# A change to a kernel

A Trainium2 kernel in raw Bass. Each change is traced through the code before it is run; then its result is given, and at the end why.

## The kernel

This version passes the check below. Parts that the changes do not touch are left out, as marked.

~~~python
from contextlib import ExitStack
import numpy as np
import concourse.bass as bass
from concourse import mybir
F32 = mybir.dt.float32
F32R = mybir.dt.float32r
BF16 = mybir.dt.bfloat16
I32 = mybir.dt.int32
U32 = mybir.dt.uint32
ALU = mybir.AluOpType
ACT = mybir.ActivationFunctionType
X_AXIS = mybir.AxisListType.X
P = 128
B, S, C = 8, 256, 128
NT = B * S // P
TPB = S // P
H, HD = 16, 64
HALF = HD // 2
LAT = 64
NG = 4
HPG = H // NG
NP = H // 2
NI = 2 * NG
E, FF = 8, 512
FB = FF // P
TOP_K = 2
NR = NT + E - 2
B1W = E * FF // P
BW = B1W + E * C // P
LN_EPS = 1e-5
NEG = -1e30
SW = P + S
def host_constants():
    f = np.float32
    inv = (f(1.0) / f(10000.0) ** (np.arange(0, HD, 2, dtype=f) / f(HD))).astype(f)
    ang = np.arange(S, dtype=f)[None, :] * np.tile(inv, HPG)[:, None]
# ... lines 37 to 49 left out
def wait(eng, s, v):
    if not isinstance(v, int) or v > 0:
        eng.wait_ge(s, v)
def build(nc, x, wqT, w_down, w_downT, w_kupT, w_vup, woT, gate_w, gate_b, w1, b1, w2, b2,
          c_rot, c_ident, c_mask, c_before, c_expert, c_excl, c_incl, c_tile, out):
    with ExitStack() as ctx:
        def sb(name, shape, dt=F32):
            return ctx.enter_context(nc.sbuf_tensor(name, shape, dt))
        def sem(name):
            return ctx.enter_context(nc.semaphore(name))
        bank = [ctx.enter_context(nc.psum_tensor(f"bank{i}", [P, 512], F32)) for i in range(8)]
        s_bank, t_bank, j_bank, o_bank, y_bank = bank[0:2], bank[2:4], bank[4:6], bank[6], bank[7]
        sorted_x = nc.dram_tensor("sorted_x", [NR * P, C], F32).ap()
        sorted_g = nc.dram_tensor("sorted_g", [NR * P, C], F32).ap()
        ident = sb("ident", [P, P])
        mask = sb("mask", [P, SW])
        x_sb = sb("x_sb", [P, NT, C])
        xn = sb("xn", [P, NT, C])
        gate = xn
        xnT_h = sb("xnT_h", [P, NT * P], F32R)
        xnT_l = sb("xnT_l", [P, NT * P], F32R)
        rot = sb("rot", [P, 2, 2 * S])
# ... lines 72 to 76 left out
        lat_all = sb("lat_all", [P, 2, NT, LAT], F32R)
# ... lines 78 to 83 left out
        b2_sb = sb("b2_sb", [3, E * C], BF16)
        rot_out = sb("rot_out", [P, 2, 2, 2 * S])
        staged = sb("staged", [P, 2, 2, 2, S])
        qk_sb = sb("qk_sb", [P, 2, NP, S])
        masked = sb("masked", [P, 2, SW])
        negmax = sb("negmax", [P, 2, 2])
        rowsum = sb("rowsum", [P, 2, 2])
        rden = sb("rden", [P, 2, 2])
        pexp = sb("pexp", [P, 2, SW])
        probs = sb("probs", [P, 2, SW])
        probsT = sb("probsT", [P, 2, 2, SW], F32R)
        lat = sb("lat", [P, 2, 2, 3 * LAT], F32R)
        ctxT = sb("ctxT", [P, NP, S])
        y_keep = sb("y_keep", [P, 4, C])
        gated = sb("gated", [P, 2, C])
        res = sb("res", [P, 2, C])
        def start_tensors():
            with ExitStack() as ph:
                t = {}
                for name, shape, dt in (
                        ("wq_in", [P, H * HD], F32), ("wdn", [LAT, C], F32), ("wdnT", [C, LAT], F32),
                        ("wdnT_h", [C, LAT], F32R), ("wdnT_l", [C, LAT], F32R),
                        ("wkup", [LAT, H * HD], F32), ("wv_sb", [P, NP, LAT], F32), ("wo_sb", [P, NP, C], F32),
                        ("gw", [C, E], F32), ("gw_h", [C, E], F32R), ("gw_l", [C, E], F32R), ("gb", [P, E], F32),
                        ("cex", [P, NT, E], F32), ("cexcl", [P, E, E], F32), ("cincl", [P, E, E], F32),
                        ("ctile", [1, NR, E], F32), ("cbef", [P, P], F32), ("cbef16", [P, P], BF16),
                        ("halfneg", [P, NT], F32), ("zeros", [P, C], F32),
                        ("st6", [P, NT, 6], F32), ("mv", [P, NT, 2], F32), ("veps", [P, NT], F32),
                        ("rstd", [P, NT], F32), ("lg", [P, NT, E], F32), ("top", [P, NT, E], F32),
                        ("topi", [P, NT, E], U32), ("topf", [P, NT, 2], F32), ("estar", [P, NT], F32),
                        ("hot", [P, NT, E], F32), ("hot16", [P, NT, E], BF16), ("cnt_i", [P, E], I32),
                        ("tiles_i", [P, E], I32), ("tiles_f", [P, E], F32), ("prod", [P, 2, E, E], F32),
                        ("excl", [P, E], F32), ("incl", [P, E], F32), ("base", [P, E], F32),
                        ("rank", [P, NT, E], F32), ("rank2", [P, NT, E], F32), ("posf", [P, NT], F32),
                        ("cmp", [1, NR, E], F32), ("tef", [1, NR], F32),
                        ("bias_in", [P, BW], F32), ("bias_rest", [P, 2, BW], F32), ("bias_parts", [P, 3, BW], BF16)):
                    t[name] = ph.enter_context(nc.sbuf_tensor(name, shape, dt))
                return t
        T = start_tensors()
# ... lines 123 to 163 left out
        proj_done = sem("proj_done")
        rope_done = sem("rope_done")
        staged_ready = sem("staged_ready")
        qk_in = [sem(f"qk_in{i}") for i in range(NG)]
        scores_done = sem("scores_done")
        masked_ready = sem("masked_ready")
        exp_done = sem("exp_done")
        rden_ready = sem("rden_ready")
        probs_ready = sem("probs_ready")
# ... lines 173 to 175 left out
        pv_done = sem("pv_done")
        ctx_ready = sem("ctx_ready")
        lat_ready = sem("lat_ready")
        y_done = sem("y_done")
        y_read = sem("y_read")
        res_ready = sem("res_ready")
        out_done = sem("out_done")
# ... lines 183 to 191 left out
        e_done = sem("e_done")
        z_ready = sem("z_ready")
        g_ready = sem("g_ready")
        g_out = sem("g_out")
        g_in = sem("g_in")
        NC_IN = 7
        rows = (slice(0, P), slice(P, SW))
        def program(eng, start, body, experts):
            start()
            body(0, False)
            experts()
            body(1, False)
            with eng.Fori(2, B - 1) as b:
                body(b, False)
            body(B - 1, True)
        def over_tile_pairs(eng, pair):
            pair(0)
            with eng.Fori(1, NR // 2) as m:
                pair(2 * m)
        def early(b):
            return isinstance(b, int) and b < 2
        block = ctx.enter_context(nc.Block())
        @block.sync
        def _(sp):
            def place(b, g):
                sp.wait_ge(staged_ready, NI * b + 2 * g + 2)
                sp.sem_inc(store_turn, 1)
                wait(sp, scores_done, H * b + HPG * (g + 1) - H)
                for hh in range(HPG):
                    for half in range(2):
                        to = HD * (hh % 2) + HALF * half
                        sp.dma_start(qk_sb[to:to + HALF, :, 2 * g + hh // 2, :],
                                     staged[HALF * hh:HALF * (hh + 1), g % 2, half]).then_inc(qk_in[g], 16)
            def start():
                sp.sem_inc(out_done, 16)
                xv = x.rearrange("b (n p) c -> p (b n) c", p=P)
                def rows_in(q):
                    n = slice(q * NT // 4, (q + 1) * NT // 4)
                    sp.dma_start(x_sb[:, n, :], xv[:, n, :]).then_inc(x_in[q], 16)
                rows_in(0)
                sp.dma_start(T["wdn"][:], w_down).then_inc(wk_in, 16)
                sp.dma_start(T["wkup"][:], w_kupT).then_inc(wk_in, 16)
                sp.dma_start(T["wq_in"][:], wqT).then_inc(wq_in, 16)
                sp.dma_start(ident[:], c_ident).then_inc(id_in, 16)
                sp.dma_start(rot[:], c_rot).then_inc(m_in, 16)
                for q in range(1, 4):
                    rows_in(q)
# ... lines 239 to 257 left out
                for i in range(3):
                    sp.dma_start(b1_sb[i:i + 1, :].rearrange("a (p f) -> a p f", f=B1W),
                                 T["bias_parts"][:, i, 0:B1W]).then_inc(fb_spread, 16)
                    sp.dma_start(b2_sb[i:i + 1, :].rearrange("a (p f) -> a p f", p=P),
                                 T["bias_parts"][:, i, B1W:BW]).then_inc(fb_spread, 16)
            def store(b):
                ov = out.rearrange("b (n p) c -> b p n c", p=P)[bass.ds(b, 1)].rearrange("a p n c -> (a p) n c")
                sp.dma_start(ov, res[:]).then_inc(out_done, 16)
            def body(b, last):
                if not last:
                    for g in range(NG):
                        place(b + 1, g)
                if not early(b):
                    sp.wait_ge(res_ready, b - 1)
                    sp.sem_inc(store_turn, 1)
                    store(b)
                if last:
                    for k in range(2):
                        sp.wait_ge(res_ready, B - 1 + k)
                        store(k)
            def experts():
                sp.wait_ge(scattered, 16 * NT)
                def pair(j):
                    for i in range(2):
                        wait(sp, xsT_done, j + i - 1)
                        sp.dma_start(xs[:, i, :], sorted_x[bass.ds((j + i) * P, P), :]).then_inc(xs_in[i], 16)
                over_tile_pairs(sp, pair)
                for q in range(2):
                    n = slice(q * NR // 2, (q + 1) * NR // 2)
                    sp.wait_ge(g_ready, q + 1)
                    sp.dma_start(sorted_g.rearrange("(j p) c -> p j c", p=P)[:, n, :], z[:, n, :]).then_inc(g_out, 16)
            program(sp, start, body, experts)
            sp.wait_ge(out_done, 16 * B + 16)
        @block.gpsimd
        def _(pool):
            def rotated(b, n):
                pool.wait_ge(rope_done, NI * b + n + 1)
                g = n // 2
                if g >= 2:
                    pool.wait_ge(qk_in[g - 2], 128 * b + 128)
                else:
                    wait(pool, qk_in[g + 2], 128 * b)
                pool.tensor_tensor(staged[:, g % 2, :, n % 2, :], rot_out[:, n % 2, :, 0:S], rot_out[:, n % 2, :, S:2 * S],
                                   op=ALU.add).then_inc(staged_ready, 1)
            def scale(b, h):
                pool.wait_ge(rden_ready, H * b + h + 1)
                wait(pool, probsT_done, H * b + h - 1)
                pool.sem_inc(scale_turn, 1)
                for i, c in enumerate(rows):
                    m = pool.tensor_scalar(probs[:, h % 2, c], pexp[:, h % 2, c], rden[:, h % 2, i:i + 1], 1.0,
                                           ALU.mult, ALU.mult)
                m.then_inc(probs_ready, 1)
            def scatter(n):
                if n == 0:
                    pool.wait_ge(zero_out, 16)
                    pool.wait_ge(pos_ready, 1)
                pool.indirect_dma_start(
                    out=sorted_x, out_offset=bass.IndirectOffsetOnAxis(ap=pos[:, n:n + 1], axis=0),
                    in_=xn[:, n, :], in_offset=None).then_inc(scattered, 16)
            def gather(n):
                if n == 0:
                    pool.wait_ge(scattered, 16 * NT)
                    pool.wait_ge(g_out, 32)
                pool.indirect_dma_start(
                    out=gate[:, n, :], out_offset=None, in_=sorted_g,
                    in_offset=bass.IndirectOffsetOnAxis(ap=pos[:, n:n + 1], axis=0)).then_inc(g_in, 16)
            def start():
                pool.memset(T["zeros"][:], 0.0).then_inc(zero_ready, 1)
                pool.memset(mask[:, P:2 * P], 0.0)
                pool.memset(lat[:].bitcast(F32), 0.0)
                pool.memset(T["halfneg"][:], -0.5).then_inc(zero_ready, 1)
                pool.wait_ge(zero_ready, 2)
                for q in range(4):
                    n = slice(q * NT // 4, (q + 1) * NT // 4)
                    pool.wait_ge(var_ready, q + 1)
                    pool.tensor_tensor(T["rstd"][:, n], T["veps"][:, n], T["halfneg"][:, n],
                                       op=ALU.pow).then_inc(rstd_ready, 1)
                    if q < 2:
                        for n in (2 * q, 2 * q + 1):
                            rotated(0, n)
                for n in range(4, NI):
                    rotated(0, n)
            def body(b, last):
                for h in range(H):
                    if not early(b):
                        if h + 1 < H:
                            scale(b, h + 1)
                        elif not last:
                            scale(b + 1, 0)
                    elif h == H - 1 and b == 1:
                        scale(2, 0)
                    if h % 2 == 0 and h > 0 and not last:
                        rotated(b + 1, h // 2 - 1)
                    if early(b) and h >= 4:
                        for n in ((2 * h - 8, 2 * h - 7) if h < 8 else (h,)):
                            (scatter, gather)[b](n)
                if not last:
                    rotated(b + 1, NI - 1)
            program(pool, start, body, lambda: None)
        @block.vector
        def _(dve):
            step = [0]
            def then(ins):
                step[0] += 1
                ins.then_inc(dve_step, 1)
                dve.wait_ge(dve_step, step[0])
            def rotate(b, n):
                dve.wait_ge(proj_done, NI * b + n + 1)
                wait(dve, staged_ready, NI * b + n - 1)
                for r in range(2):
                    m = dve.tensor_tensor(rot_out[:, n % 2, r, :], j_bank[n % 2][:], rot[:, r, :], op=ALU.mult)
                m.then_inc(rope_done, 1)
            def row_max(b, h):
                for i, c in enumerate(rows):
                    t = dve.tensor_tensor_reduce(masked[:, h % 2, c], s_bank[h % 2][:, c], mask[:, c], -1.0, -NEG * 1e8,
                                                 ALU.add, ALU.min, negmax[:, h % 2, i:i + 1])
                t.then_inc(masked_ready, 1)
            def denominators(b, h, ahead=True):
                dve.wait_ge(exp_done, H * b + h + 1)
                if ahead:
                    dve.wait_ge(scores_done, H * b + h + 3)
                dve.reciprocal(rden[:, h % 2, :], rowsum[:, h % 2, :]).then_inc(rden_ready, 1)
            def scale(b, h):
                dve.wait_ge(rden_ready, H * b + h + 1)
                wait(dve, probsT_done, H * b + h - 1)
                for i, c in enumerate(rows):
                    m = dve.tensor_scalar(probs[:, h % 2, c], pexp[:, h % 2, c], rden[:, h % 2, i:i + 1], None, ALU.mult)
                m.then_inc(probs_ready, 1)
            def probs_low(b, h):
                dve.wait_ge(probsT_high, H * b + h + 1)
                dve.tensor_tensor(probsT[:, h % 2, 1, :], t_bank[h % 2][:, 0:SW], probsT[:, h % 2, 0, :].bitcast(F32),
                                  op=ALU.subtract).then_inc(probsT_ready, 1)
            def stats(q):
                dve.wait_ge(x_in[q], 16)
                n4 = range(q * NT // 4, (q + 1) * NT // 4)
                for n in n4:
                    last = dve.bn_stats(T["st6"][:, n, :], x_sb[:, n, :])
                then(last)
                for n in n4:
                    last = dve.bn_aggr(T["mv"][:, n, :], T["st6"][:, n, :])
                then(last)
                n = slice(q * NT // 4, (q + 1) * NT // 4)
                dve.tensor_scalar(T["veps"][:, n], T["mv"][:, n, 1], LN_EPS, None, ALU.add).then_inc(var_ready, 1)
            def normalise(q):
                dve.wait_ge(rstd_ready, q + 1)
                for n in range(q * NT // 4, (q + 1) * NT // 4):
                    dve.tensor_scalar(xn[:, n, :], x_sb[:, n, :], T["mv"][:, n, 0:1], T["rstd"][:, n:n + 1],
                                      ALU.subtract, ALU.mult).then_inc(xn_ready, 1)
            def turned_low(q):
                dve.wait_ge(xT_high, q + 1)
                c = slice(q * 512, (q + 1) * 512)
                dve.tensor_tensor(xnT_l[:, c], bank[q][:], xnT_h[:, c].bitcast(F32), op=ALU.subtract).then_inc(xT_low, 1)
# ... lines 410 to 427 left out
            def route_place():
# ... lines 429 to 446 left out
                then(dve.tensor_reduce(T["tef"][:], T["cmp"][:], X_AXIS, ALU.add))
                dve.tensor_scalar(tile_e[:], T["tef"][:], float(E - 1), None, ALU.min).then_inc(tile_ready, 1)
            def split_biases():
                parts, rest = T["bias_parts"], T["bias_rest"]
# ... lines 451 to 456 left out
            def start():
                def weight_low(n, lo, hi, whole, k):
                    dve.wait_ge(wsplit_high, n + 1)
                    dve.scalar_tensor_tensor(out=lo, in0=whole, scalar=k, in1=hi.bitcast(F32), op0=ALU.mult,
                                             op1=ALU.subtract).then_inc(wsplit_low, 1)
                dve.memset(ones16[:], 1.0).then_inc(hot_ready, 1)
                stats(0)
                normalise(0)
                weight_low(0, wq_l[:], wq_h[:], T["wq_in"][:], HD ** -0.5)
                for q in range(2):
                    dve.wait_ge(wk_high, q + 1)
                    c = slice(q * 512, (q + 1) * 512)
                    dve.tensor_tensor(wk_l[:, c], bank[4 + q][:], wk_h[:, c].bitcast(F32),
                                      op=ALU.subtract).then_inc(wk_low, 1)
                turned_low(0)
                dve.wait_ge(m_in, 48)
                for n in range(2):
                    rotate(0, n)
                for q in range(1, 4):
                    stats(q)
                    normalise(q)
                    for n in (2 * q, 2 * q + 1):
                        rotate(0, n)
                    turned_low(q)
                weight_low(1, T["wdnT_l"][:], T["wdnT_h"][:], T["wdnT"][:], 1.0)
                weight_low(2, T["gw_l"][:], T["gw_h"][:], T["gw"][:], 1.0)
                for q in range(2):
                    dve.wait_ge(lat_high, q + 1)
                    n = slice(q * NT // 2, (q + 1) * NT // 2)
                    dve.tensor_tensor(lat_all[:, 1, n, :], bank[2 + q][:].rearrange("p (n l) -> p n l", l=LAT),
                                      lat_all[:, 0, n, :].bitcast(F32), op=ALU.subtract).then_inc(lat_low, 1)
                dve.wait_ge(zero_ready, 2)
                for h in range(3):
                    dve.wait_ge(scores_done, h + 1)
                    if h == 2:
                        dve.wait_ge(exp_done, 1)
                    row_max(0, h)
                dve.wait_ge(c_in, 16 * NC_IN)
                dve.tensor_copy(T["cbef16"][:], T["cbef"][:]).then_inc(hot_ready, 1)
                denominators(0, 0, ahead=False)
                scale(0, 0)
            def body(b, last):
                for h in range(H):
                    if h + 1 < H:
                        denominators(b, h + 1, ahead=(h + 3 < H or not last))
                    elif not last:
                        denominators(b + 1, 0)
                    if h + 3 < H:
                        row_max(b, h + 3)
                    elif not last:
                        row_max(b + 1, h + 3 - H)
                    if early(b) and (h + 1 < H or b == 0):
                        scale(b + (h + 1) // H, (h + 1) % H)
                    if h == 0:
                        wait(dve, pv_done, H * b)
                        dve.tensor_copy(lat[:, :, :, LAT:2 * LAT],
                                        lat_all[:, :, bass.ds(2 * b, 2), :].bitcast(F32)).then_inc(lat_ready, 1)
                    probs_low(b, h)
                    if h % 2 == 0 and h > 0 and not last:
                        rotate(b + 1, h // 2 - 1)
                    if isinstance(b, int) and b == 0 and h < 4:
                        (route_top, route_index, split_biases, route_place)[h]()
                if not last:
                    rotate(b + 1, NI - 1)
                dve.wait_ge(y_done, b + 1)
                if early(b):
                    dve.tensor_copy(y_keep[:, 2 * b:2 * b + 2, :].rearrange("p n c -> p (n c)"),
                                    y_bank[:, 0:2 * C]).then_inc(y_read, 1)
                else:
                    dve.wait_ge(g_in, 16 * NT)
                    dve.wait_ge(out_done, 16 * b - 16)
                    dve.tensor_tensor(gated[:].rearrange("p n c -> p (n c)"), y_bank[:, 0:2 * C],
                                      gate[:, bass.ds(2 * b, 2), :].rearrange("p n c -> p (n c)"),
                                      op=ALU.mult).then_inc(y_read, 1)
                    dve.wait_ge(y_read, b + 1)
                    dve.tensor_tensor(res[:], gated[:], x_sb[:, bass.ds(2 * b, 2), :], op=ALU.add).then_inc(res_ready, 1)
                if last:
                    for k in range(2):
                        dve.tensor_tensor(y_keep[:, 2 * k:2 * k + 2, :], y_keep[:, 2 * k:2 * k + 2, :],
                                          gate[:, 2 * k:2 * k + 2, :], op=ALU.mult).then_inc(y_read, 1)
                        dve.wait_ge(y_read, B + k + 1)
                        dve.wait_ge(out_done, 16 * (B - 1 + k))
                        dve.tensor_tensor(res[:], y_keep[:, 2 * k:2 * k + 2, :], x_sb[:, 2 * k:2 * k + 2, :],
                                          op=ALU.add).then_inc(res_ready, 1)
            def experts():
                def pair(j):
                    dve.wait_ge(xsT_done, j + 2)
                    wait(dve, h_done, j)
                    dve.tensor_copy(xsT[:].rearrange("p i n -> p (i n)"), bank[0][:, 0:2 * P]).then_inc(xsT_ready, 2)
                    for i in range(2):
                        dve.wait_ge(hidT_done, j + i + 1)
                        wait(dve, e_done, j + i - 1)
                        dve.tensor_copy(hidT[:, i].rearrange("p k n -> p (k n)"), t_bank[i][:]).then_inc(hidT_ready, 1)
                    for i in range(2):
                        dve.wait_ge(e_done, j + i + 1)
                        dve.tensor_scalar(z[:, bass.ds(j + i, 1), :].rearrange("p a c -> p (a c)"), bank[6 + i][:, 0:C],
                                          float(TOP_K), None, ALU.mult).then_inc(z_ready, 1)
                over_tile_pairs(dve, pair)
            program(dve, start, body, experts)
        @block.scalar
        def _(act):
            def exponentials(b, h):
                act.wait_ge(masked_ready, H * b + h + 1)
                wait(act, probs_ready, H * b + h - 1)
                for i, c in enumerate(rows):
                    e = act.activation(pexp[:, h % 2, c], masked[:, h % 2, c], ACT.Exp, bias=negmax[:, h % 2, i:i + 1],
                                       scale=-1.0, accum_out=rowsum[:, h % 2, i:i + 1])
                e.then_inc(exp_done, 1)
            def probs_high(b, h):
                act.wait_ge(probsT_done, H * b + h + 1)
                wait(act, pv_done, H * b + h - 1)
                act.copy(probsT[:, h % 2, 0, :], t_bank[h % 2][:, 0:SW]).then_inc(probsT_high, 1)
            def ctx_out(b, p):
                act.wait_ge(pv_done, H * b + 2 * p + 2)
                if p == 0:
                    wait(act, y_done, b)
                act.copy(ctxT[:, p, :], o_bank[:, 0:S]).then_inc(ctx_ready, 1)
            def start():
                act.wait_ge(wq_in, 16)
                act.mul(wq_h[:], T["wq_in"][:], HD ** -0.5).then_inc(wsplit_high, 1)
                act.wait_ge(wk_done, 1)
                for q in range(2):
                    act.copy(wk_h[:, q * 512:(q + 1) * 512], bank[4 + q][:]).then_inc(wk_high, 1)
                for q in range(4):
                    act.wait_ge(xT_done, q + 1)
                    act.copy(xnT_h[:, q * 512:(q + 1) * 512], bank[q][:]).then_inc(xT_high, 1)
                act.wait_ge(w_in, 48)
                act.copy(T["wdnT_h"][:], T["wdnT"][:]).then_inc(wsplit_high, 1)
                act.wait_ge(c_in, 16 * NC_IN)
                act.copy(T["gw_h"][:], T["gw"][:]).then_inc(wsplit_high, 1)
                act.wait_ge(vo_done, 1)
                for q in range(2):
                    act.copy(vo_sb[:, 4 * q:4 * q + 4, :].rearrange("p n c -> p (n c)"), bank[6 + q][:]).then_inc(vo_ready, 1)
                for q in range(2):
                    act.wait_ge(lat_done, q + 1)
                    n = slice(q * NT // 2, (q + 1) * NT // 2)
                    act.copy(lat_all[:, 0, n, :], bank[2 + q][:].rearrange("p (n l) -> p n l", l=LAT)).then_inc(lat_high, 1)
                for h in range(2):
                    exponentials(0, h)
            def body(b, last):
                for h in range(H):
                    if h + 2 < H:
                        exponentials(b, h + 2)
                    elif not last:
                        exponentials(b + 1, h + 2 - H)
                    probs_high(b, h)
                    if h % 2 == 0 and h > 0:
                        ctx_out(b, h // 2 - 1)
                ctx_out(b, NP - 1)
            def experts():
                def pair(j):
                    for i in range(2):
                        act.wait_ge(h_done, j + i + 1)
                        wait(act, hidT_done, j + i - 1)
                        act.activation(hid[:, i, :], j_bank[i][:], ACT.Gelu).then_inc(hid_ready, 1)
                over_tile_pairs(act, pair)
                for q in range(2):
                    n = slice(q * NR // 2, (q + 1) * NR // 2)
                    act.wait_ge(z_ready, (q + 1) * NR // 2)
                    act.activation(z[:, n, :], z[:, n, :], ACT.Silu).then_inc(g_ready, 1)
            program(act, start, body, experts)
        @block.tensor
        def _(pe):
            def split_matmul(o, lhs, rhs, start=True, stop=True):
                (lh, ll), (rh, rl) = lhs, rhs
                pe.matmul(o, lh, rh, start=start, stop=False)
                pe.matmul(o, lh, rl, start=False, stop=False)
                return pe.matmul(o, ll, rh, start=False, stop=stop)
            def project(b, n):
                g, w = n // 2, ((wq_h, wq_l), (wk_h, wk_l))[n % 2]
                wait(pe, rope_done, NI * b + n - 1)
                for half in range(2):
                    c = slice((2 * g + half) * P, (2 * g + half + 1) * P)
                    m = split_matmul(j_bank[n % 2][:, half * S:(half + 1) * S], [v[:, c] for v in w],
                                     [v[:, bass.ds(b * S, S)] for v in (xnT_h, xnT_l)])
                m.then_inc(proj_done, 1)
            def scores(b, h):
                r, p = slice(HD * (h % 2), HD * (h % 2) + HD), h // 2
                if h % HPG == 0:
                    pe.wait_ge(qk_in[h // HPG], 128 * b + 128)
                wait(pe, masked_ready, H * b + h - 1)
                pe.matmul(s_bank[h % 2][:, 0:P], qk_sb[r, 0, p, 0:P], qk_sb[r, 1, p, 0:P], start=True, stop=True)
                pe.matmul(s_bank[h % 2][:, P:SW], qk_sb[r, 0, p, P:S], qk_sb[r, 1, p, :],
                          start=True, stop=True).then_inc(scores_done, 1)
            def turn(b, h):
                pe.wait_ge(probs_ready, H * b + h + 1)
                wait(pe, probsT_ready, H * b + h - 1)
                for k in range(3):
                    t = pe.transpose(t_bank[h % 2][:, k * P:(k + 1) * P], probs[:, h % 2, k * P:(k + 1) * P], ident[:])
                t.then_inc(probsT_done, 1)
            def values(b, h):
                if h == 0:
                    pe.wait_ge(lat_ready, b + 1)
                if h % 2 == 0:
                    wait(pe, ctx_ready, NP * b + h // 2)
                pe.wait_ge(probsT_ready, H * b + h + 1)
                c = slice(LAT, 3 * LAT) if h % 2 == 0 else slice(0, 2 * LAT)
                split_matmul(o_bank[:, 0:S], [lat[:, k, 0, c] for k in range(2)],
                             [probsT[:, h % 2, k, 0:S] for k in range(2)], start=(h % 2 == 0), stop=False)
                split_matmul(o_bank[:, P:S], [lat[:, k, 1, c] for k in range(2)],
                             [probsT[:, h % 2, k, S:SW] for k in range(2)], start=False,
                             stop=(h % 2 == 1)).then_inc(pv_done, 1)
            def output(b, p):
                if p == 0:
                    wait(pe, y_read, b)
                pe.wait_ge(ctx_ready, NP * b + p + 1)
                for i in range(2):
                    m = pe.matmul(y_bank[:, i * C:(i + 1) * C], ctxT[:, p, i * P:(i + 1) * P], vo_sb[:, p, :],
                                  start=(p == 0 and i == 0), stop=(p == NP - 1), skip_group_check=True)
                if p == NP - 1:
                    m.then_inc(y_done, 1)
# ... lines 668 to 672 left out
            def count_tokens():
                hot16 = T["hot16"]
                pe.wait_ge(hot_ready, 3)
                pe.matmul(y_bank[:, 0:NT * E], T["cbef16"][:], hot16[:].rearrange("p n e -> p (n e)"),
                          start=True, stop=False, skip_group_check=True)
                for n in range(NT - 1):
                    pe.matmul(y_bank[:, (n + 1) * E:NT * E].rearrange("p (n e) -> p n e", e=E), ones16[:],
                              hot16[:, n:n + 1, :].broadcast_to([P, NT - 1 - n, E]),
                              start=False, stop=(n == NT - 2), skip_group_check=True)
                for n in range(NT):
                    m = pe.matmul(y_bank[:, 256:256 + E], ones16[:], hot16[:, n, :], start=False, stop=(n == NT - 1),
                                  skip_group_check=True)
                m.then_inc(cnt_done, 1)
# ... lines 686 to 721 left out
            def body(b, last):
                for h in range(H):
                    if h + 3 < H:
                        scores(b, h + 3)
                    elif not last:
                        scores(b + 1, h + 3 - H)
                    if isinstance(b, int) and b == 0 and h == 0:
                        pe.wait_ge(lat_low, 2)
                    turn(b, h)
                    if h > 0:
                        values(b, h - 1)
                    first = isinstance(b, int) and b == 0
                    if first and h == 2:
                        count_tokens()
                    if first and h == 7:
                        pe.wait_ge(pos_ready, 1)
                        for p in range(3):
                            output(b, p)
                    elif h % 2 and h >= (9 if first else 3):
                        output(b, h // 2 - 1)
                    if h % 2 and not last and h < H - 1:
                        project(b + 1, h // 2)
                values(b, H - 1)
                if not last:
                    project(b + 1, NI - 1)
                output(b, NP - 1)
            def experts():
                pe.wait_ge(fb_spread, 96)
                pe.wait_ge(f_in, 16 * (1 + FB))
                pe.wait_ge(tile_ready, 1)
                pe.wait_ge(masked_ready, H + 3)
                pe.wait_ge(rope_done, 2 * NI)
                pe.wait_ge(y_read, 1)
                def pair(j):
                    e = [pe.value_load(tile_e[0:1, bass.ds(j + i, 1)], min_val=0, max_val=E - 1) for i in range(2)]
                    for i in range(2):
                        wait(pe, xs_in[i], j * 8 + 16)
                        wait(pe, xsT_ready, j)
                        pe.transpose(bank[0][:, i * P:(i + 1) * P], xs[:, i, :], ident[:]).then_inc(xsT_done, 1)
                    for i in range(2):
                        pe.wait_ge(xsT_ready, j + 2)
                        wait(pe, hid_ready, j + i - 1)
                        pe.matmul(j_bank[i][:], ones16[0:3, :], b1_sb[:, bass.ds(e[i] * FF, FF)], start=True, stop=False)
                        pe.matmul(j_bank[i][:], xsT[:, i, :], w1_sb[:, bass.ds(e[i] * FF, FF)],
                                  start=False, stop=True).then_inc(h_done, 1)
                    for i in range(2):
                        pe.wait_ge(hid_ready, j + i + 1)
                        wait(pe, hidT_ready, j + i - 1)
                        for k in range(FB):
                            t = pe.transpose(t_bank[i][:, k * P:(k + 1) * P], hid[:, i, k * P:(k + 1) * P], ident[:])
                        t.then_inc(hidT_done, 1)
                    for i in range(2):
                        pe.wait_ge(hidT_ready, j + i + 1)
                        wait(pe, z_ready, j + i - 1)
                        pe.matmul(bank[6 + i][:, 0:C], ones16[0:3, :], b2_sb[:, bass.ds(e[i] * C, C)], start=True, stop=False)
                        for k in range(FB):
                            m = pe.matmul(bank[6 + i][:, 0:C], hidT[:, i, k, :],
                                          w2_sb[:, k, :, :].rearrange("p e c -> p (e c)")[:, bass.ds(e[i] * C, C)],
                                          start=False, stop=(k == FB - 1))
                        m.then_inc(e_done, 1)
                over_tile_pairs(pe, pair)
                pe.wait_ge(z_ready, NR)
            program(pe, start, body, experts)
def kernel(**inputs):
    import concourse.bacc as bacc
    from concourse.bass_utils import run_bass_kernel_spmd
    g = {k: np.asarray(v) for k, v in inputs.items()}
    by_half = lambda w: w.reshape(NG, HPG, 2, HALF, -1).transpose(4, 0, 2, 1, 3).reshape(w.shape[1], H * HD)
    arrays = {
        "x": g["L0_attn_x"],
        "wqT": by_half(g["L0_attn_wq"]),
        "w_down": g["L0_attn_w_kv_down"],
        "w_downT": g["L0_attn_w_kv_down"].T,
        "w_kupT": by_half(g["L0_attn_w_k_up"]),
        "w_vup": g["L0_attn_w_v_up"].reshape(NP, 2 * HD, LAT).transpose(1, 0, 2),
        "woT": g["L0_attn_wo"].reshape(C, NP, 2 * HD).transpose(2, 1, 0),
        "gate_w": g["L0_ffn_gate_w"],
        "gate_b": g["L0_ffn_gate_b"],
        "w1": g["L0_ffn_w1"],
        "b1": g["L0_ffn_b1"],
        "w2": g["L0_ffn_w2"],
        "b2": g["L0_ffn_b2"],
        **host_constants(),
    }
    arrays = {k: np.ascontiguousarray(v) for k, v in arrays.items()}
    nc = bacc.Bacc("TRN2", target_bir_lowering=False, num_devices=1)
    aps = {k: nc.dram_tensor(f"in_{k}", v.shape, mybir.dt.from_np(v.dtype), kind="ExternalInput").ap()
           for k, v in arrays.items()}
    out = nc.dram_tensor("out", (B, S, C), F32, kind="ExternalOutput").ap()
    build(nc, **aps, out=out)
    r = run_bass_kernel_spmd(nc, [{f"in_{k}": v for k, v in arrays.items()}], core_ids=[0])
    return r.results[0]["out"]
~~~

## The check

Each version is built for the chip and then run in the instruction-level simulator with its race detector on. The run must end, and the outputs must be finite and agree with the reference within bounds. A version can fail by a data race, a semaphore race, a deadlock, NaN or inf, wrong values, a read of memory that it has not written, or a refusal by the build. The simulator fills memory that was never written with NaN and refuses most reads of bytes that still belong to an earlier tile. The race detector takes semaphore waits and drains, with what follows from them, as order. Queue order serves between TensorE's matmuls and transposes, except in the row-tile case below; on another engine it does not order a compute instruction's write after an earlier compute instruction's read, whatever the distance. It also counts as data races, when nothing orders them, two engines on one PSUM bank and 32-partition quadrant, reads included; two matmuls from different row tiles of one tiling mode into one bank and quadrant; and two Pool instructions in which different Q7 cores both read or both write the same 16 partitions, the cores being counted from each operand's start partition. A wait on an engine's compute instruction covers its earlier compute instructions. Most reads of SBUF or PSUM bytes last written under another tensor's name are refused, padding included.

## Change 1, to the kernel above

~~~diff
--- before.py
+++ after.py
@@ -87,14 +87,14 @@
         qk_sb = sb("qk_sb", [P, 2, NP, S])
         masked = sb("masked", [P, 2, SW])
         negmax = sb("negmax", [P, 2, 2])
-        rowsum = sb("rowsum", [P, 2, 2])
-        rden = sb("rden", [P, 2, 2])
-        pexp = sb("pexp", [P, 2, SW])
+        rowsum = sb("rowsum", [P, 4, 2])
+        rden = sb("rden", [P, 4, 2])
+        pexp = sb("pexp", [P, 4, SW])
         probs = sb("probs", [P, 2, SW])
         probsT = sb("probsT", [P, 2, 2, SW], F32R)
         lat = sb("lat", [P, 2, 2, 3 * LAT], F32R)
         ctxT = sb("ctxT", [P, NP, S])
-        y_keep = sb("y_keep", [P, 4, C])
+        y_keep = sb("y_keep", [P, 2, C])
         gated = sb("gated", [P, 2, C])
         res = sb("res", [P, 2, C])
         def start_tensors():
@@ -195,21 +195,28 @@
         g_out = sem("g_out")
         g_in = sem("g_in")
         NC_IN = 7
+        POOL_HEADS = 5
         rows = (slice(0, P), slice(P, SW))
-        def program(eng, start, body, experts):
+        def program(eng, start, body, finish, experts):
             start()
             body(0, False)
+            finish(0)
             experts()
             body(1, False)
             with eng.Fori(2, B - 1) as b:
                 body(b, False)
             body(B - 1, True)
+            finish(B - 1)
         def over_tile_pairs(eng, pair):
             pair(0)
             with eng.Fori(1, NR // 2) as m:
                 pair(2 * m)
-        def early(b):
-            return isinstance(b, int) and b < 2
+        def at(b, *which):
+            return isinstance(b, int) and b in which
+        def after(b, h):
+            return (b, h + 1) if h + 1 < H else (b + 1, 0)
+        def by_pool(b, h):
+            return not at(b, 0, 1) or (b == 0 and h < POOL_HEADS)
         block = ctx.enter_context(nc.Block())
         @block.sync
         def _(sp):
@@ -264,17 +271,22 @@
                 ov = out.rearrange("b (n p) c -> b p n c", p=P)[bass.ds(b, 1)].rearrange("a p n c -> (a p) n c")
                 sp.dma_start(ov, res[:]).then_inc(out_done, 16)
             def body(b, last):
-                if not last:
-                    for g in range(NG):
-                        place(b + 1, g)
-                if not early(b):
+                if not at(b, 0):
+                    place(b, NG - 1)
+                if not at(b, 0, 1):
                     sp.wait_ge(res_ready, b - 1)
                     sp.sem_inc(store_turn, 1)
+                    store(b - 1)
+                if not last:
+                    for g in range(NG - 1):
+                        place(b + 1, g)
+                else:
+                    sp.wait_ge(res_ready, B - 1)
+                    store(0)
+            def finish(b):
+                if b == B - 1:
+                    sp.wait_ge(res_ready, B)
                     store(b)
-                if last:
-                    for k in range(2):
-                        sp.wait_ge(res_ready, B - 1 + k)
-                        store(k)
             def experts():
                 sp.wait_ge(scattered, 16 * NT)
                 def pair(j):
@@ -286,7 +298,7 @@
                     n = slice(q * NR // 2, (q + 1) * NR // 2)
                     sp.wait_ge(g_ready, q + 1)
                     sp.dma_start(sorted_g.rearrange("(j p) c -> p j c", p=P)[:, n, :], z[:, n, :]).then_inc(g_out, 16)
-            program(sp, start, body, experts)
+            program(sp, start, body, finish, experts)
             sp.wait_ge(out_done, 16 * B + 16)
         @block.gpsimd
         def _(pool):
@@ -304,7 +316,7 @@
                 wait(pool, probsT_done, H * b + h - 1)
                 pool.sem_inc(scale_turn, 1)
                 for i, c in enumerate(rows):
-                    m = pool.tensor_scalar(probs[:, h % 2, c], pexp[:, h % 2, c], rden[:, h % 2, i:i + 1], 1.0,
+                    m = pool.tensor_scalar(probs[:, h % 2, c], pexp[:, h % 4, c], rden[:, h % 4, i:i + 1], 1.0,
                                            ALU.mult, ALU.mult)
                 m.then_inc(probs_ready, 1)
             def scatter(n):
@@ -337,23 +349,19 @@
                             rotated(0, n)
                 for n in range(4, NI):
                     rotated(0, n)
+                scale(0, 0)
             def body(b, last):
                 for h in range(H):
-                    if not early(b):
-                        if h + 1 < H:
-                            scale(b, h + 1)
-                        elif not last:
-                            scale(b + 1, 0)
-                    elif h == H - 1 and b == 1:
-                        scale(2, 0)
-                    if h % 2 == 0 and h > 0 and not last:
-                        rotated(b + 1, h // 2 - 1)
-                    if early(b) and h >= 4:
+                    if not (last and h == H - 1) and by_pool(*after(b, h)):
+                        scale(*after(b, h))
+                    if h == 1 and not at(b, 0):
+                        rotated(b, NI - 1)
+                    if h % 2 and h > 1 and not last:
+                        rotated(b + 1, (h - 3) // 2)
+                    if at(b, 0, 1) and h >= 4:
                         for n in ((2 * h - 8, 2 * h - 7) if h < 8 else (h,)):
                             (scatter, gather)[b](n)
-                if not last:
-                    rotated(b + 1, NI - 1)
-            program(pool, start, body, lambda: None)
+            program(pool, start, body, lambda b: None, lambda: None)
         @block.vector
         def _(dve):
             step = [0]
@@ -361,12 +369,13 @@
                 step[0] += 1
                 ins.then_inc(dve_step, 1)
                 dve.wait_ge(dve_step, step[0])
-            def rotate(b, n):
-                dve.wait_ge(proj_done, NI * b + n + 1)
-                wait(dve, staged_ready, NI * b + n - 1)
-                for r in range(2):
-                    m = dve.tensor_tensor(rot_out[:, n % 2, r, :], j_bank[n % 2][:], rot[:, r, :], op=ALU.mult)
-                m.then_inc(rope_done, 1)
+            def rotate(b, n, r):
+                if r == 0:
+                    dve.wait_ge(proj_done, NI * b + n + 1)
+                    wait(dve, staged_ready, NI * b + n - 1)
+                m = dve.tensor_tensor(rot_out[:, n % 2, r, :], j_bank[n % 2][:], rot[:, r, :], op=ALU.mult)
+                if r == 1:
+                    m.then_inc(rope_done, 1)
             def row_max(b, h):
                 for i, c in enumerate(rows):
                     t = dve.tensor_tensor_reduce(masked[:, h % 2, c], s_bank[h % 2][:, c], mask[:, c], -1.0, -NEG * 1e8,
@@ -376,12 +385,14 @@
                 dve.wait_ge(exp_done, H * b + h + 1)
                 if ahead:
                     dve.wait_ge(scores_done, H * b + h + 3)
-                dve.reciprocal(rden[:, h % 2, :], rowsum[:, h % 2, :]).then_inc(rden_ready, 1)
+                dve.reciprocal(rden[:, h % 4, :], rowsum[:, h % 4, :]).then_inc(rden_ready, 1)
             def scale(b, h):
+                if at(b, 0) and h == POOL_HEADS:
+                    dve.wait_ge(probs_ready, h)
                 dve.wait_ge(rden_ready, H * b + h + 1)
                 wait(dve, probsT_done, H * b + h - 1)
                 for i, c in enumerate(rows):
-                    m = dve.tensor_scalar(probs[:, h % 2, c], pexp[:, h % 2, c], rden[:, h % 2, i:i + 1], None, ALU.mult)
+                    m = dve.tensor_scalar(probs[:, h % 2, c], pexp[:, h % 4, c], rden[:, h % 4, i:i + 1], None, ALU.mult)
                 m.then_inc(probs_ready, 1)
             def probs_low(b, h):
                 dve.wait_ge(probsT_high, H * b + h + 1)
@@ -471,12 +482,14 @@
                 turned_low(0)
                 dve.wait_ge(m_in, 48)
                 for n in range(2):
-                    rotate(0, n)
+                    for r in range(2):
+                        rotate(0, n, r)
                 for q in range(1, 4):
                     stats(q)
                     normalise(q)
                     for n in (2 * q, 2 * q + 1):
-                        rotate(0, n)
+                        for r in range(2):
+                            rotate(0, n, r)
                     turned_low(q)
                 weight_low(1, T["wdnT_l"][:], T["wdnT_h"][:], T["wdnT"][:], 1.0)
                 weight_low(2, T["gw_l"][:], T["gw_h"][:], T["gw"][:], 1.0)
@@ -494,50 +507,58 @@
                 dve.wait_ge(c_in, 16 * NC_IN)
                 dve.tensor_copy(T["cbef16"][:], T["cbef"][:]).then_inc(hot_ready, 1)
                 denominators(0, 0, ahead=False)
-                scale(0, 0)
+            def latents(b):
+                wait(dve, pv_done, H * b)
+                dve.tensor_copy(lat[:, :, :, LAT:2 * LAT],
+                                lat_all[:, :, bass.ds(2 * b, 2), :].bitcast(F32)).then_inc(lat_ready, 1)
+            def gate_product(b):
+                dve.wait_ge(y_done, b + 1)
+                dve.wait_ge(g_in, 16 * NT)
+                dve.wait_ge(out_done, 16 * b)
+                dve.tensor_tensor(gated[:].rearrange("p n c -> p (n c)"), y_bank[:, 0:2 * C],
+                                  gate[:, bass.ds(2 * b, 2), :].rearrange("p n c -> p (n c)"),
+                                  op=ALU.mult).then_inc(y_read, 1)
+            def residual(b):
+                dve.wait_ge(y_read, b + 1)
+                dve.tensor_tensor(res[:], gated[:], x_sb[:, bass.ds(2 * b, 2), :], op=ALU.add).then_inc(res_ready, 1)
             def body(b, last):
                 for h in range(H):
-                    if h + 1 < H:
-                        denominators(b, h + 1, ahead=(h + 3 < H or not last))
-                    elif not last:
-                        denominators(b + 1, 0)
+                    if not (last and h == H - 1):
+                        denominators(*after(b, h), ahead=(h + 3 < H or (h + 1 < H and not last)))
                     if h + 3 < H:
                         row_max(b, h + 3)
                     elif not last:
                         row_max(b + 1, h + 3 - H)
-                    if early(b) and (h + 1 < H or b == 0):
-                        scale(b + (h + 1) // H, (h + 1) % H)
+                    if not last and not by_pool(*after(b, h)):
+                        scale(*after(b, h))
+                    probs_low(b, h)
                     if h == 0:
-                        wait(dve, pv_done, H * b)
-                        dve.tensor_copy(lat[:, :, :, LAT:2 * LAT],
-                                        lat_all[:, :, bass.ds(2 * b, 2), :].bitcast(F32)).then_inc(lat_ready, 1)
-                    probs_low(b, h)
-                    if h % 2 == 0 and h > 0 and not last:
-                        rotate(b + 1, h // 2 - 1)
-                    if isinstance(b, int) and b == 0 and h < 4:
+                        latents(b)
+                        if not at(b, 0, 1):
+                            rotate(b, NI - 1, 1)
+                    elif not last:
+                        if h % 2:
+                            rotate(b + 1, h // 2, 0)
+                        else:
+                            rotate(b + 1, h // 2 - 1, 1)
+                    if h == 2 and not at(b, 0, 1):
+                        gate_product(b - 1)
+                    if h == 3 and not at(b, 0, 1):
+                        residual(b - 1)
+                    if at(b, 0) and h < 4:
                         (route_top, route_index, split_biases, route_place)[h]()
-                if not last:
-                    rotate(b + 1, NI - 1)
-                dve.wait_ge(y_done, b + 1)
-                if early(b):
-                    dve.tensor_copy(y_keep[:, 2 * b:2 * b + 2, :].rearrange("p n c -> p (n c)"),
-                                    y_bank[:, 0:2 * C]).then_inc(y_read, 1)
+                    if last and h == 8:
+                        dve.wait_ge(out_done, 16 * (B - 1))
+                        then(dve.tensor_tensor(y_keep[:], y_keep[:], gate[:, 0:2, :], op=ALU.mult))
+                        dve.tensor_tensor(res[:], y_keep[:], x_sb[:, 0:2, :], op=ALU.add).then_inc(res_ready, 1)
+            def finish(b):
+                if b == 0:
+                    rotate(1, NI - 1, 1)
+                    dve.wait_ge(y_done, 1)
+                    dve.tensor_copy(y_keep[:].rearrange("p n c -> p (n c)"), y_bank[:, 0:2 * C]).then_inc(y_read, 1)
                 else:
-                    dve.wait_ge(g_in, 16 * NT)
-                    dve.wait_ge(out_done, 16 * b - 16)
-                    dve.tensor_tensor(gated[:].rearrange("p n c -> p (n c)"), y_bank[:, 0:2 * C],
-                                      gate[:, bass.ds(2 * b, 2), :].rearrange("p n c -> p (n c)"),
-                                      op=ALU.mult).then_inc(y_read, 1)
-                    dve.wait_ge(y_read, b + 1)
-                    dve.tensor_tensor(res[:], gated[:], x_sb[:, bass.ds(2 * b, 2), :], op=ALU.add).then_inc(res_ready, 1)
-                if last:
-                    for k in range(2):
-                        dve.tensor_tensor(y_keep[:, 2 * k:2 * k + 2, :], y_keep[:, 2 * k:2 * k + 2, :],
-                                          gate[:, 2 * k:2 * k + 2, :], op=ALU.mult).then_inc(y_read, 1)
-                        dve.wait_ge(y_read, B + k + 1)
-                        dve.wait_ge(out_done, 16 * (B - 1 + k))
-                        dve.tensor_tensor(res[:], y_keep[:, 2 * k:2 * k + 2, :], x_sb[:, 2 * k:2 * k + 2, :],
-                                          op=ALU.add).then_inc(res_ready, 1)
+                    gate_product(b)
+                    residual(b)
             def experts():
                 def pair(j):
                     dve.wait_ge(xsT_done, j + 2)
@@ -552,15 +573,15 @@
                         dve.tensor_scalar(z[:, bass.ds(j + i, 1), :].rearrange("p a c -> p (a c)"), bank[6 + i][:, 0:C],
                                           float(TOP_K), None, ALU.mult).then_inc(z_ready, 1)
                 over_tile_pairs(dve, pair)
-            program(dve, start, body, experts)
+            program(dve, start, body, finish, experts)
         @block.scalar
         def _(act):
             def exponentials(b, h):
                 act.wait_ge(masked_ready, H * b + h + 1)
-                wait(act, probs_ready, H * b + h - 1)
+                wait(act, probs_ready, H * b + h - 3)
                 for i, c in enumerate(rows):
-                    e = act.activation(pexp[:, h % 2, c], masked[:, h % 2, c], ACT.Exp, bias=negmax[:, h % 2, i:i + 1],
-                                       scale=-1.0, accum_out=rowsum[:, h % 2, i:i + 1])
+                    e = act.activation(pexp[:, h % 4, c], masked[:, h % 2, c], ACT.Exp, bias=negmax[:, h % 2, i:i + 1],
+                                       scale=-1.0, accum_out=rowsum[:, h % 4, i:i + 1])
                 e.then_inc(exp_done, 1)
             def probs_high(b, h):
                 act.wait_ge(probsT_done, H * b + h + 1)
@@ -600,8 +621,11 @@
                     elif not last:
                         exponentials(b + 1, h + 2 - H)
                     probs_high(b, h)
+                    if h == 0 and not at(b, 0, 1):
+                        ctx_out(b - 1, NP - 1)
                     if h % 2 == 0 and h > 0:
                         ctx_out(b, h // 2 - 1)
+            def finish(b):
                 ctx_out(b, NP - 1)
             def experts():
                 def pair(j):
@@ -614,7 +638,7 @@
                     n = slice(q * NR // 2, (q + 1) * NR // 2)
                     act.wait_ge(z_ready, (q + 1) * NR // 2)
                     act.activation(z[:, n, :], z[:, n, :], ACT.Silu).then_inc(g_ready, 1)
-            program(act, start, body, experts)
+            program(act, start, body, finish, experts)
         @block.tensor
         def _(pe):
             def split_matmul(o, lhs, rhs, start=True, stop=True):
@@ -725,25 +749,27 @@
                         scores(b, h + 3)
                     elif not last:
                         scores(b + 1, h + 3 - H)
-                    if isinstance(b, int) and b == 0 and h == 0:
+                    if at(b, 0) and h == 0:
                         pe.wait_ge(lat_low, 2)
                     turn(b, h)
                     if h > 0:
                         values(b, h - 1)
-                    first = isinstance(b, int) and b == 0
-                    if first and h == 2:
+                    elif not at(b, 0, 1):
+                        values(b - 1, H - 1)
+                    if at(b, 0) and h == 2:
                         count_tokens()
-                    if first and h == 7:
+                    if at(b, 0) and h == 7:
                         pe.wait_ge(pos_ready, 1)
                         for p in range(3):
                             output(b, p)
-                    elif h % 2 and h >= (9 if first else 3):
+                    elif h == 1 and not at(b, 0, 1):
+                        output(b - 1, NP - 1)
+                    elif h % 2 and h >= (9 if at(b, 0) else 3):
                         output(b, h // 2 - 1)
-                    if h % 2 and not last and h < H - 1:
+                    if h % 2 == 0 and not last:
                         project(b + 1, h // 2)
+            def finish(b):
                 values(b, H - 1)
-                if not last:
-                    project(b + 1, NI - 1)
                 output(b, NP - 1)
             def experts():
                 pe.wait_ge(fb_spread, 96)
@@ -781,7 +807,7 @@
                         m.then_inc(e_done, 1)
                 over_tile_pairs(pe, pair)
                 pe.wait_ge(z_ready, NR)
-            program(pe, start, body, experts)
+            program(pe, start, body, finish, experts)
 def kernel(**inputs):
     import concourse.bacc as bacc
     from concourse.bass_utils import run_bass_kernel_spmd
~~~

### Trace

1. The hunks, in order.
 - Buffers: `rowsum`, `rden` and `pexp` go from 2 to 4 slots. `y_keep` shrinks to `[P, 2, C]`.
 - `program` gains `finish`. `at`, `after` and `by_pool` are new, with `POOL_HEADS = 5`.
 - SP: `place(b, 3)` moves to body b, `store(b - 1)` goes in body b, `store(0)` in the last body, `store(7)` in `finish`. Touches `res`, `res_ready`, `out_done`, `qk_sb`.
 - Pool: `scale(0..4)` of batch 0, `rotated` one odd head later, n = 7 in the next body.
 - DVE: `rotate` is split by r. `denominators` has a new `ahead` expression. `latents`, `gate_product` and `residual` are deferred to the next body, and `y_keep` is finished at h = 8 of the last one.
 - ACT: `pexp` slots are h % 4, and `ctx_out(b-1, 7)` is at h = 0 of the next body.
 - PE: `values(b-1, 15)` at h = 0, `output(b-1, 7)` at h = 1, `project` on even heads.

2. Four slots. `exponentials(b,h)` waits `probs_ready` >= 16b+h-3, so the scale of head h-4 is done. For h = 4, b = 0 that is 1. The scale waited `rden_ready`, so the reciprocal of that `rowsum` slot is over too. `masked` stays at two slots: `row_max(b, h+3)` follows `denominators(b, h+1)`, whose `exp_done` >= 16b+h+2 covers the exponential of h+1, the last reader of that slot. Closed.

3. Can `probs_ready` be incremented by Pool and DVE unordered? Pool does heads 0 to 4 and DVE starts at 5 after `dve.wait_ge(probs_ready, h)` with h = 5. Back to Pool at `scale(2,0)`: it waits `rden_ready` >= 33, from a reciprocal that DVE issues after `scale(1,15)`, and a wait covers earlier DVE instructions. Closed.

4. Rope pipeline. `project(b+1, n)` is at h = 2n and waits `rope_done` >= 8(b+1)+n-1. For n = 1, h = 2 this is 8(b+1), met by `rotate(b, 7, 1)` at DVE h = 0 of the same body (in `finish(0)` for b = 1). `rotate(b+1, 1, 0)` at h = 3 waits `staged_ready` >= 8(b+1), met by Pool's `rotated(b, 7)` at h = 1. That needs `qk_in[1]` >= 128b+128, from `place(b, 1)` of the body before. The experts' use of `j_bank` waits `rope_done` >= 16, reached in `finish(0)`. No cycle.

5. SP order for b = 2: `place(2,3)` waits `staged_ready` 24 (Pool h = 1) and `scores_done` 32. Then `res_ready` 1 comes from `residual(1)` at DVE h = 3. `place(3,0)` then waits `staged_ready` 26. Scores of batch 3 start only at h = 13. `rotated(3,2)` needs `qk_in[3]` >= 384, from `place(2,3)`, which is earlier. No deadlock.

6. Deferred tail. PE `values(b-1,15)` at h = 0 follows `turn(b,0)`. `latents(b)` waits `pv_done` >= 16b after `probs_low(b,0)`. `output(b-1,7)` at h = 1 gives `y_done` = b, `gate_product(b-1)` at DVE h = 2 gives `y_read` = b, and `output(b,0)` at h = 3 waits for `y_read` b. `ctx_out(b,0)` waits `y_done` b. Counts agree.

7. Scores ahead. What orders `row_max` after the matmul of its head? It has no wait of its own; `denominators(b', h')` with `ahead` waits `scores_done` >= 16b'+h'+3, exactly the head that the next `row_max` reads. The new argument is `ahead=(h + 3 < H or (h + 1 < H and not last))`.
 - Body 0, h = 0: True, `scores_done` >= 4, then `row_max(0,3)`. Good.
 - h = 13: True (14 < 16), `denominators(0,14)` waits 17, then `row_max(1,0)`. Good.
 - h = 14: True, `denominators(0,15)` waits 18, then `row_max(1,1)`. Good.
 - h = 15: 18 < 16 is false and 16 < 16 is false, so `ahead` is False. `denominators(1,0)` waits only `exp_done` >= 17. Then `row_max(b + 1, h + 3 - H)` is `row_max(1,2)`, reading `s_bank[0]`, which needs `scores_done` >= 19. The old code called `denominators(b + 1, 0)` with its default True, which waited for 19.

8. Does another wait imply 19? PE issues `scores(1,2)` at h = 15, after `turn(0,14)`, `values(0,13)` and `project(1,7)` of h = 14. Before `row_max(1,2)` DVE has met `scores_done` 18, `probsT_high` 15 (from `turn(0,14)`), `proj_done` for `rotate(1,6,0)` at h = 13, and `exp_done` 17. `exp_done` 17 is ACT's `exponentials(1,0)`, needing `masked_ready` 17 and `probs_ready` 13. All of those lie before `scores(1,2)` in PE's stream. `rotate(1,7,0)` and `probs_low(0,15)` come after `row_max(1,2)` on DVE. In the other direction `scores(1,2)` waits `masked_ready` >= 17 only, which is `row_max(1,0)`. So the matmul's write and the DVE read of the same bank, all four quadrants, are unordered. The Trainium skill's PSUM page says that two engines on one bank and quadrant at once is a collision, and that bank accesses must be guarded by semaphore. The same gap repeats at h = 15 of every later body that is not the last.

9. `out_done` counts. SP's start gives 16. Stores 1 to 6 bring 112 before the last body's h = 8, where `dve.wait_ge(out_done, 16 * (B - 1))` is 112: good. `store(0)` then reads `res` and would bring 128. `finish(7)` calls `gate_product(7)`, whose `dve.wait_ge(out_done, 16 * b)` is again 112, already met. `residual(7)` then writes `res[:]` with nothing waiting for `store(0)`; its `y_read` >= 8 is a DVE increment. This is a second race, late, between a DMA read and a DVE write.

10. `y_keep` with two tiles: written in `finish(0)`, multiplied at h = 8 through `then`, which waits on `dve_step`, before the add. `gate` was covered by `g_in` in `gate_product(6)`. Closed.

11. Weighing. No deadlock and no unwritten read appears before the end of body 0. The first fault met is `row_max(1,2)` at h = 15 of body 0, where the wait for `scores_done` 19 is missing on every schedule; the `res` overwrite in the last `finish` ranks second. Either is a data race. Should PE lag, stale scores could give wrong values, but the detector should speak first. The forecast is a data race on `s_bank[0]`.

Verdict before the run: it fails with a data race (chance of passing: 3 in 100).

### Result

The version failed with a data race.

~~~text
PsumBankConflict: PSUM bank conflict (core 0): DVE READ(bank0) and the earlier PE WRITE(bank0) both use PSUM bank 0, partitions 0-31, and nothing orders them: the earlier instruction is PE instruction #437 and engine DVE is only synchronized with PE instructions through #423.
Prior Instruction I-3028 :  PE Matmult out=[dt.float32@bank0_set+128:[[512, 128], [1, 256]]] in=[dt.float32@qk_sb_set+2304:[[4096, 64], [1, 256]], dt.float32@qk_sb_set+384:[[4096, 64], [1, 128]]] start_tensor_calc=True stop_tensor_calc=True tile_size=(64, 128) tile_position=(0, 0)  update:S[scores_done]++1
Current Instruction I-1214 : DVE TENSOR_TENSOR_REDUCE_ADD_MIN out=[dt.float32@masked_set:[[768, 128], [1, 128]], dt.float32@negmax_set:[[4, 128], [1, 1]]] in=[dt.float32@bank0_set:[[512, 128], [1, 128]], dt.float32@mask_set:[[384, 128], [1, 128]], 100000000000000000000000000000000000000, -1] isa_opcode=174 verify=True op_name=TENSOR_TENSOR_REDUCE_ADD_MIN rd1_en=True subdim=0 shape=CustomDveShape.TTSS imm2=0.0 row=1 perf_max=0 stateful=False 
~~~

## Trying a fix

Steps 7 and 8 found it: PE #437 is the second matmul of `scores(1, 2)` on bank0, and DVE, synchronised through #423, runs `row_max(1, 2)`. A repair can restore the wait for `scores_done` 19. Step 9's missing wait before `residual(7)` is mended too.

~~~diff
--- before.py
+++ after.py
@@ -525,5 +525,5 @@
                 for h in range(H):
                     if not (last and h == H - 1):
-                        denominators(*after(b, h), ahead=(h + 3 < H or (h + 1 < H and not last)))
+                        denominators(*after(b, h), ahead=(h + 3 < H or not last))
                     if h + 3 < H:
                         row_max(b, h + 3)
@@ -559,4 +559,5 @@
                 else:
                     gate_product(b)
+                    dve.wait_ge(out_done, 16 * B)
                     residual(b)
             def experts():
~~~

At h = 15 DVE now waits for `scores(b + 1, 2)`, whose own `masked_ready` need was met by `row_max(b + 1, 0)` at h = 13, so no cycle arises. The last `res` write waits for 128, which the start, stores 1 to 6 and `store(0)` supply; `store(7)` comes afterwards. The remaining risk is a fault later in the deferred tail or in left-out lines, since the run stopped early. Passing is likely. Chance of passing: 87 in 100.

The patched version passed the check.

The run confirms that both waits together pass the check; the patched version was not run on a chip. The renewed wait for `scores_done` cures the reported race and restores only the order the kernel had, so by it only `denominators(b + 1, 0)` running before `scores(b + 1, 2)` is given up. A renewed wait for `scores_done` 19 is not the only possible repair: by the code, `row_max(b + 1, 2)` placed after `probs_low(b, 15)` would be ordered too, since the `probsT_high` count waited for there follows `turn(b, 15)`, which PE issues after `scores(b + 1, 2)` (not run). The `out_done` hunk was not tested alone. Its wait could also stand before `gate_product(b)`, which would hold that product back as well.

## Why change 1 failed

Two engines on one PSUM bank and quadrant need an order, reads included; the check states this rule. Before the change, `denominators(b + 1, 0)` took the default `ahead=True` and so waited for the scores that the next `row_max` reads. The PSUM page of the Trainium skill says that an actual overlap raises a hardware error and that colliding reads mostly return wrong data. DVE could also read scores not yet written, so wrong values are possible on a chip (not run).

The trace in hindsight. The forecast of the failure was right, and steps 7 and 8 decided it. Step 1 is wrong on one point: `latents(b)` is not deferred to the next body but stays at h = 0 of body b, where it moves behind `probs_low(b, 0)`, as step 6 has it; the verdict does not rest on this. The message confirms bank 0, head 2 and the PE write against the DVE read; the batch is not printed and comes from the code. The second fault, in step 9, also recounts: `gate_product(7)` waits for 16 * 7 = 112, while `store(0)` brings `out_done` to 128, so `residual(7)` could overwrite `res` during that store. No run reported it: the first stopped earlier, and the patched version waits for 16 * B = 128 before `residual(7)`.

To carry over. When a condition that enables a wait is rewritten during a loop restructuring, evaluate the old and new forms at the wrap-around iteration, and check which later access relied on that wait. When a final step moves, recompute its completion count against every store now issued before it.
